# A change to a kernel

A Trainium2 kernel in raw Bass. Each change is traced through the code before it is run; then its result is given, and at the end why.

## The inputs

From the reference program:

~~~python
kernel_name = 'mk_gps_d1_gnn_r8_34b063'
~~~

The reference program's inputs, by name, type and shape:

~~~text
x: float32 [6250, 256]
src: int32 [206250]
dst: int32 [206250]
L0_gnn_W: float32 [256, 256]
L0_gnn_b: float32 [256]
L0_mix_w_qkv: float32 [1536, 256]
L0_mix_w_out: float32 [256, 512]
L0_mix_b_out: float32 [256]
L0_ffn_gate_w: float32 [256, 8]
L0_ffn_gate_b: float32 [8]
L0_ffn_w1: float32 [8, 256, 1024]
L0_ffn_b1: float32 [8, 1024]
L0_ffn_w2: float32 [8, 1024, 256]
L0_ffn_b2: float32 [8, 256]
~~~

## The kernel

This version passes the check below. Parts that the changes do not touch are left out, as marked.

~~~python
import concourse.bass as bass
import numpy as np
from concourse import mybir
from collections import namedtuple
from contextlib import ExitStack
F32 = mybir.dt.float32
F32R = mybir.dt.float32r
F16 = mybir.dt.float16
BF16 = mybir.dt.bfloat16
I32 = mybir.dt.int32
ALU = mybir.AluOpType
ACT = mybir.ActivationFunctionType
AX = mybir.AxisListType
P = 128
N = 6250
D = 256
DC = D // P
E = 206250
NB = -(-N // P)
NPAD = NB * P
# ... lines 21 to 37 left out
SLOT = 64
TILES = P // 2
CHUNK = 16
CG = CHUNK // 4
CHUNKS = TILES // CHUNK
GROUP = 4
SLOTS = TILES // GROUP
# ... lines 45 to 50 left out
NE = 8
# ... lines 52 to 60 left out
NQ = NB // 2
EPS = 1e-5
KV_C = 22
H_LATE = {KV_C: (21, 22, 23, *range(24, 35)), KV_C + 1: (*range(35, 40), *range(9)), NQ: (9, 10, 11, *range(40, NB))}
H_POOL = range(12, 21)
N_LATE = sum(len(t) for t in H_LATE.values())
H_TILES = 3
N_TILES = N_LATE - len(H_LATE[NQ]) + H_TILES
HPLACES = (0, 2)
# ... lines 70 to 73 left out
EB = 7
# ... lines 75 to 82 left out
DG = D + NE
GROUPS = ((0, CT // 2), (CT // 2, CT // 4), (CT // 2 + CT // 4, CT - CT // 2 - CT // 4))
UPS = len(GROUPS) * FC
Y_STEPS = 2
NY = 4
# ... lines 88 to 94 stand in the diff
        return ctx.enter_context(nc.sbuf_tensor(name, shape, dt))
    def sem(name):
        return ctx.enter_context(nc.semaphore(name))
    def dram(name, shape, dt=F32):
        return nc.dram_tensor(name, shape, dt, kind="Internal").ap()
    src_pad = dram("src_pad", (E + SLOT,), I32)
# ... lines 101 to 106 stand in the diff
    reg_a = room(early, "reg_a", [P, NB * D])
    reg_c = room(early, "reg_c", [P, 8832])
    reg_e = room(early, "reg_e", [P, 4448])
# ... lines 110 to 116 left out
    reg_b = sb("reg_b", [P, NB * D])
    reg_d = sb("reg_d", [P, 3328])
    xn_all = reg_a[:, 0:NB * D].rearrange("p (t d) -> p t d", t=NB)
    ATN = NB * P // 2
    AT = [reg_a[:, k * ATN:(k + 1) * ATN].bitcast(F16).rearrange("p (h d) -> p h d", h=NB) for k in range(2)]
    HIN, LON = CHUNK * 2 * NB // 2, CHUNK * P // 2
    o = 2 * ATN
# ... lines 124 to 132 stand in the diff
    gx = [reg_b[:, 2 * WN + k * GXN:2 * WN + (k + 1) * GXN].rearrange("p (c d) -> p c d", c=CT) for k in range(2)]
# ... lines 134 to 152 left out
    for _ in range(HBUF):
# ... lines 154 to 182 left out
    slot_src = reg_d[:, 0:NB * SLOT].bitcast(I32).rearrange("p (b j) -> p b j", b=NB)
# ... lines 184 to 190 left out
    v_sb = reg_e[:, 3104:4128].rearrange("p (m d) -> p m d", m=2)
# ... lines 192 to 197 stand in the diff
    mix_inv = reg_e[:, 2560:2560 + DG]
# ... lines 199 to 203 left out
    iota_k = sb("iota_k", [P, SLOT])
    ident = sb("ident", [P, P])
# ... lines 206 to 220 left out
    row_f, row_i = sb("row_f", [P, NB]), sb("row_i", [P, NB], I32)
# ... lines 222 to 227 stand in the diff
    x_idx = sb("x_idx", [P, 1], I32)
# ... lines 229 to 232 left out
    deg_rs = sb("deg_rs", [P, NB])
# ... lines 234 to 236 left out
    norm_bc, gnn_b_bc = sb("norm_bc", [P, D]), sb("gnn_b_bc", [P, D])
    mix_bc, b_out_bc = sb("mix_bc", [P, DG]), sb("b_out_bc", [P, D])
    gate_w_sb = sb("gate_w_sb", [P, DC, NE])
    gate_b_bc = sb("gate_b_bc", [P, NE])
# ... lines 241 to 263 left out
        for _ in range(n - 1):
# ... lines 265 to 275 left out
    bank = [ctx.enter_context(nc.psum_tensor(f"bank{k}", [P, 512], F32)) for k in range(8)]
# ... lines 277 to 286 left out
    agg_ps = bank[0:2]
    tile_ps = [bank[k] for k in (2, 5, 6, 3)]
# ... lines 289 to 294 left out
    total_ps = bank[2][:, 3 * NE:4 * NE]
# ... lines 296 to 302 stand in the diff
    edge_set, end_ready, degin_set, degT_ready, more_set, more_out = (
        sem(n) for n in ("edge_set", "end_ready", "degin_set", "degT_ready", "more_set", "more_out"))
    slots_in, key_int = sem("slots_in"), sem("key_int")
# ... lines 306 to 309 left out
    deg_set = sem("deg_set")
# ... lines 311 to 329 stand in the diff
    unit_set, unit_hi, unit_lo = sem("unit_set"), sem("unit_hi"), sem("unit_lo")
# ... lines 331 to 335 left out
    fin_mix, fin_relu, fin_ss, fin_nr, fin_var, fin_sd2, fin_xn2, fin_xn2T, fin_xn2T_out, fin_xn2_hi, fin_xn2_lo = (
        sem(n) for n in ("fin_mix", "fin_relu", "fin_ss", "fin_nr", "fin_var", "fin_sd2", "fin_xn2",
                         "fin_xn2T", "fin_xn2T_out", "fin_xn2_hi", "fin_xn2_lo"))
    fin_gate, tok_st, out_st = sem("fin_gate"), sem("tok_st"), sem("out_st")
    route_d, route_exp, route_hot, route_cum, slot_hot, slot_used, inv_added = (
        sem(n) for n in ("route_d", "route_exp", "route_hot", "route_cum", "slot_hot", "slot_used", "inv_added"))
# ... lines 342 to 348 left out
        sem(n) for n in ("xT_ready", "xT_hi_set", "xT_lo_set", "up_ready", "hid_full_set", "hid_hi_set", "hid_lo_set"))
    down_ready, y_read, y_scaled, y_dve, y_fixed, y_ready = (
        sem(n) for n in ("down_ready", "y_read", "y_scaled", "y_dve", "y_fixed", "y_ready"))
# ... lines 352 to 366 left out
        first = next(places)
        for _ in range(n - 1):
# ... lines 369 to 374 left out
    last_fin = Finish(
        one(D), halves(place_of(D)), one(D), one(D), one(D), one(TOKW), halves(reg_c[:, 0:D]),
        halves(reg_c[:, D:2 * D]), [place_of(D)], *(place_of(1) for _ in range(6)), [place_of(6)], one(2),
        bank[3][:, 0:D].rearrange("p (m d) -> p m d", m=1), halves(bank[5][:, 0:D]))
    rooms = iter(range(2 * D, LON))
    def of_three(n):
        at = [next(rooms) for _ in range(3 * n)]
# ... lines 382 to 391 left out
    def fin_of(q):
# ... lines 393 to 399 stand in the diff
        def pairs(with_rounds):
            if ahead:
                ahead()
                blocks(with_rounds)
            def pair(q):
                gnn(q * 2 + 3, 1, lambda place: first(q, place), with_rounds)
                gnn(q * 2 + 4, 0, lambda place: second(q, place), with_rounds)
            pair(0)
            with eng.Fori(1, NQ - 2) as q:
                pair(q)
            pair(NQ - 2)
        if not ahead:
            blocks(True)
        all_rounds = eng.value_load(more_at[0:1, NB:NB + 1], min_val=0, max_val=XMAX)
# ... lines 414 to 420 stand in the diff
        pair(0)
        with eng.Fori(0, KV_C // 2 - 1) as i:
            pair(i * 2 + 1, 1)
            pair(i * 2 + 2, 0)
# ... lines 425 to 430 stand in the diff
        return isinstance(b, int) and b == n
    def blocks_of(q):
        return 1 if isinstance(q, int) and q == NQ else 2
    def head_cols(h):
        return slice(h * INNER, (h + 1) * INNER)
    def apart(eng):
        eng.sem_inc(passed, 1)
# ... lines 438 to 445 left out
    def sum_part(s):
        return range((s - 1) * NB // (SLOTS - 1), s * NB // (SLOTS - 1)) if s else range(0)
    def last_block(b):
        return fixed(b, NB - 1)
    def h_tiles(q, half):
        first = sum(len(t) for p, t in H_LATE.items() if p < q)
# ... lines 452 to 463 left out
    def if_filled(eng, count, g, work, signals, also=None):
# ... lines 465 to 476 left out
        t0, n = GROUPS[g]
# ... lines 478 to 485 left out
    def _(sp):
# ... lines 487 to 507 left out
        sp.dma_start(wq[:, :, :], wv[:, 0:IC, :]).then_inc(w_in2, 16)
# ... lines 509 to 517 stand in the diff
                n = LAST if rows is x_bias or rows is out else P
            rows = rows[ds(first, n), :]
# ... lines 520 to 584 left out
    def _(pool):
# ... lines 586 to 601 left out
        for half in range(2):
            at = slice(half * DH, (half + 1) * DH)
            g.memset(center[at, at], -1.0 / DH).then_inc(pool_c, 1)
        pool.wait_ge(pool_c, 9)
# ... lines 606 to 616 stand in the diff
        mark(utri[:, :], ALU.is_gt, 0, 1.0, [[-1, P]], 1).then_inc(consts, 1)
        mark(valid[:, :], ALU.is_gt, LAST, 0.0, [[0, 1]], -1).then_inc(consts, 1)
        mark(next_row[:, :], ALU.not_equal, -1, 1.0, [[-1, P]], 1).then_inc(consts, 1)
# ... lines 620 to 640 left out
        def chain(ins):
            n_edge[0] += 1
            ins.then_inc(edge_pool, 1)
            pool.wait_ge(edge_pool, n_edge[0])
# ... lines 645 to 684 left out
        def more(b, rounds):
            def work(r):
# ... lines 687 to 699 left out
                g.indirect_dma_start(out=x_src[:, :], out_offset=None, in_=src_table,
                                     in_offset=bass.IndirectOffsetOnAxis(ap=x_idx[:, 0:1], axis=0)
                                     ).then_inc(x_in_s, 16)
            more_rounds(pool, rounds, work)
        def h_part(tiles):
# ... lines 705 to 712 stand in the diff
        g.dma_start(x_bias[:, :], b_out.rearrange("(a d) -> a d", a=1).to_broadcast([N, D]), accum_op=ALU.add
# ... lines 714 to 719 left out
        def gnn(b, k, fin, with_rounds=True):
            if with_rounds and not fixed(b, 0):
# ... lines 722 to 728 stand in the diff
        pool.wait_ge(out_st, 16 * (NQ + 2))
# ... lines 730 to 733 left out
        def take(k, c, sem_in):
            nc.gpsimd.indirect_dma_start(out=gx[k][:, c, :], out_offset=None, in_=tok_rows[:, :],
                                         in_offset=bass.IndirectOffsetOnAxis(ap=take_idx[k][:, c:c + 1], axis=0),
# ... lines 737 to 803 left out
    def _(act):
# ... lines 805 to 890 left out
        def kv_pair(q, k, rows=0):
# ... lines 892 to 915 left out
        def roots():
            act.wait_ge(deg_set, 1)
            a.activation(deg_sd[:, :], deg[:, :], ACT.Sqrt, scale=HSCALE ** 2).then_inc(deg_rt, 1)
            act.wait_ge(degin_set, 2)
            a.activation(in_sd[:, :], rin[:, :], ACT.Sqrt, scale=HSCALE ** 2).then_inc(deg_rt, 1)
# ... lines 921 to 927 stand in the diff
# ... lines 928 to 989 left out
        def gnn(b, k, fin, with_rounds=True):
            if fixed(b, 1):
                act.wait_ge(h_pool, len(H_POOL))
                act.wait_ge(more_out, 1)
                act.wait_ge(deg_ok, 2)
            for s in range(SLOTS):
                act.wait_ge(tile_ready, b * SLOTS + s + 1)
                apart(act)
                tile_evac(k, s, s % len(tile_ps)).then_inc(tile_out, 1)
                if s == 2 and not last_block(b):
                    key_evac(b + 1, 1 - k)
                if fin:
                    fin(s)
            if not fixed(b, 0):
                more(b - 1, 1 - k, rounds_of(act, b - 1) if with_rounds else None)
        def prepare(b, s):
            if (b, s) == (0, 9):
                act.wait_ge(mix_prep, MIX["r_ready"])
                for m in range(2):
                    ins = a.activation(r_sb[:, 2 * m:2 * m + 2, :].rearrange("p c d -> p (c d)"), r_ps[m][:, :],
                                       ACT.Copy, scale=1.0 / N)
# ... lines 1011 to 1017 stand in the diff
                act.wait_ge(mix_prep, MIX["mix_max"])
                a.activation(mix_bc[:, :], mix_bc[:, :], ACT.Sqrt).then_inc(mix_prep, 1)
# ... lines 1020 to 1030 stand in the diff
                    ins = a.activation(o.junk[m], o.relu[:, m, :], ACT.Square, accum_out=o.ss[:, m:m + 1])
                ins.then_inc(fin_ss, 1)
            if s == 11:
                act.wait_ge(fin_ss, q + 1)
                a.activation(o.nr[:, 0:w], o.ss[:, 0:w], ACT.Sqrt).then_inc(fin_nr, 1)
        def second(q, s):
            w, o = blocks_of(q), fin_of(q)
            if s == 3:
                act.wait_ge(fin_var, q + 1)
                a.activation(o.sd2[:, 0:w], o.mv[:, 0:w, 1], ACT.Sqrt, bias=eps[:, :]).then_inc(fin_sd2, 1)
            if s == 4:
                act.wait_ge(fin_xn2, q + 1)
                a.activation(o.xn2_hl[:, 0, 0:w, :], o.tok[:, 0:w, 0:D], ACT.Copy, scale=HSCALE).then_inc(fin_xn2_hi, 1)
            if s == 11:
                act.wait_ge(fin_xn2T, q + 1)
                a.activation(o.xn2T[:, :, 0:w, :], o.tp_ps[:, :, 0:w, :], ACT.Copy).then_inc(fin_xn2T_out, 1)
            if s == 15:
                exps(q)
# ... lines 1049 to 1054 left out
        def tail():
# ... lines 1056 to 1065 left out
            for s in (3, 4, 11):
# ... lines 1067 to 1073 stand in the diff
        def high_rows(e, ps):
# ... lines 1075 to 1124 left out
    def _(pe):
        t_ = nc.tensor
# ... lines 1127 to 1167 left out
        def early_steps():
# ... lines 1169 to 1175 stand in the diff
            pe.wait_ge(head_set, 1)
# ... lines 1177 to 1212 left out
        def thirds(out_ps, m, right, left=xnT_t):
# ... lines 1214 to 1281 left out
        def block_keys(b, k):
            pe.wait_ge(key_set, b + 1)
            keys_T(key_t[k][:, 0, :], key_t[k][:, 1, :]).then_inc(key_ready, 1)
        def late_pair(q, k):
            def beside(n):
# ... lines 1287 to 1294 left out
                if (q, n) == (NQ - 1, 0):
                    block_keys(0, 0)
                    pe.wait_ge(more_set, 1)
# ... lines 1298 to 1304 stand in the diff
            if (b, s) == (0, 5):
# ... lines 1306 to 1322 left out
        def build(c, s, bk):
            for i in range(GROUP):
                ins = t_.matmul(tile_ps[bk][:, i * 2 * NB:(i + 1) * 2 * NB], lo_ring[c][:, s % CG * GROUP + i, :],
                                hi_ring[c][:, s % CG * GROUP + i, :], start=True, stop=True)
            return ins
# ... lines 1328 to 1334 stand in the diff
            def work(r):
                pe.wait_ge(x_key, r + 1)
# ... lines 1337 to 1347 left out
                pe.wait_ge(x_tile_out, r * SLOTS + SLOTS)
                apart(pe)
# ... lines 1350 to 1385 stand in the diff
                if fixed(q, 0):
                    pe.wait_ge(mix_prep, MIX["mix_set"])
                pe.wait_ge(xT_ld, (q + 1) * 16)
                for m in range(w):
                    ins = thirds(o.mix_ps[:, m, :], m, lambda l, c: mix_hl[:, l, c, 0:D], o.xnT)
                ins.then_inc(fin_mix, 1)
            if s == 14 and not first_pair(q):
                place(q - 1)
# ... lines 1394 to 1416 left out
        def count(q, w=2, o=pair_route):
            pe.wait_ge(route_hot, q + 1)
            for m in range(w):
                t_.matmul(o.cum_ps[:, m, :], utri16[:, :], o.hot[:, m, :], start=True, stop=False)
                for j in range(m):
                    t_.matmul(o.cum_ps[:, m, :], ones16[:, :], o.hot[:, j, :], start=False, stop=False)
                ins = t_.matmul(o.cum_ps[:, m, :], ones16[:, :], routed[:, :], start=False, stop=True)
            ins.then_inc(route_cum, 1)
        def place(q, w=2, o=pair_route):
            pe.wait_ge(slot_hot, q + 1)
            for m in range(w):
                ins = t_.matmul(inv_ps, o.low_hot[:, m, :], o.high_val[:, m, :], start=(m == 0), stop=(m == w - 1))
            ins.then_inc(slot_used, 1)
# ... lines 1430 to 1460 left out
            busy(30)
# ... lines 1462 to 1468 stand in the diff
                    pe.wait_ge(gx_first[p], 32)
# ... lines 1470 to 1524 left out
    def _(dve):
        v_ = nc.vector
        n_pre = [0]
        def link(ins):
            n_pre[0] += 1
            ins.then_inc(dve_pre, 1)
            dve.wait_ge(dve_pre, n_pre[0])
# ... lines 1532 to 1635 left out
        def hist_pair(q, _=0):
# ... lines 1637 to 1650 left out
        def block_ends():
            dve.wait_ge(end_ready, 1)
            v_.tensor_tensor(deg_in[:, :], end_ps, edge_0[:, 0:NB], ALU.subtract).then_inc(degin_set, 1)
# ... lines 1654 to 1672 stand in the diff
            if k == 0:
# ... lines 1674 to 1699 left out
        def late_pair(q, _):
# ... lines 1701 to 1718 left out
            if q == NQ:
                h_low(q, 0)
                mix_input()
                chunk(0, 2, 2).then_inc(tiles_set, 1)
                h_low(q, 1)
# ... lines 1724 to 1741 stand in the diff
                dve.wait_ge(x_in_s, r * 16 + 16)
                left = deg_k[:, ds(b, 1)]
# ... lines 1744 to 1756 left out
                for c in range(CHUNKS):
                    if c:
                        dve.wait_ge(x_tile, r * SLOTS + c * CG)
                    g0 = c * CHUNK
# ... lines 1761 to 1767 stand in the diff
                        dve.wait_ge(tile_ready, b * SLOTS)
                    chunk(k, CHUNKS - 1, RING - 1).then_inc(tiles_set, 1)
                elif not fixed(b, NB - 1):
                    if c == 1:
                        dve.wait_ge(key_out, b + 2)
                    dve.wait_ge(tile_ready, b * SLOTS + c * CG)
# ... lines 1774 to 1792 stand in the diff
# ... lines 1793 to 1800 left out
        def prepare(b, c):
# ... lines 1802 to 1815 left out
            if (b, c) == (2, 3):
# ... lines 1817 to 1828 stand in the diff
                else:
                    dve.sem_inc(fin_dve, ROUTE_STEPS)
                n[0] = ROUTE_STEPS
            if c == 3:
                if not first_pair(q) and not fixed(q, NQ):
                    add_slots(q - 1)
                if not fixed(q, NQ):
                    mix_rows(q)
# ... lines 1837 to 1853 left out
        def mix_rows(q):
            w, o = blocks_of(q), fin_of(q)
            dve.wait_ge(fin_mix, q + 1)
            step(v_.tensor_tensor(o.mixed[:, 0:w, :], o.mix_ps[:, 0:w, :],
# ... lines 1858 to 1867 stand in the diff
                dve.wait_ge(fin_sd2, q + 1)
                step(v_.reciprocal(o.rstd[:, 0:w], o.sd2[:, 0:w]), q)
                for m in range(w):
                    ins = v_.tensor_scalar(o.tok[:, m, 0:D], o.tok[:, m, D:2 * D], o.mv[:, m, 0:1], o.rstd[:, m:m + 1],
                                           ALU.subtract, ALU.mult)
                ins.then_inc(fin_xn2, 1)
            if c == 1:
                dve.wait_ge(fin_xn2_hi, q + 1)
                v_.scalar_tensor_tensor(o.xn2_hl[:, 1, 0:w, :], o.tok[:, 0:w, 0:D], HSCALE, o.xn2_hl[:, 0, 0:w, :],
                                        ALU.mult, ALU.subtract).then_inc(fin_xn2_lo, 1)
# ... lines 1878 to 1897 left out
        def add_slots(p):
            dve.wait_ge(inv_added, p + 1)
            dve.wait_ge(slot_used, p + 2)
            v_.tensor_tensor(inv_acc[:, :], inv_acc[:, :], inv_ps, ALU.add).then_inc(inv_added, 1)
        def route(p, q, w=2, o=pair_route):
# ... lines 1903 to 1929 left out
        def tail():
# ... lines 1931 to 1944 left out
# ... lines 1945 to 1951 stand in the diff
            n_inv[0] += 1
            ins.then_inc(inv_dve, 1)
            dve.wait_ge(inv_dve, n_inv[0])
# ... lines 1955 to 2052 left out
~~~

## The check

Each version is built for the chip and then run in the instruction-level simulator with its race detector on. The run must end, and the outputs must be finite and agree with the reference within bounds. A version can fail by a data race, a semaphore race, a deadlock, NaN or inf, wrong values, a read of memory that it has not written, or a refusal by the build. The simulator fills memory that was never written with NaN and refuses most reads of bytes that still belong to an earlier tile. The race detector takes semaphore waits and drains, with what follows from them, as order. Queue order serves between TensorE's matmuls and transposes, except in the row-tile case below; on another engine it does not order a compute instruction's write after an earlier compute instruction's read, whatever the distance. It also counts as data races, when nothing orders them, two engines on one PSUM bank and 32-partition quadrant, reads included; two matmuls from different row tiles of one tiling mode into one bank and quadrant; and two Pool instructions in which different Q7 cores both read or both write the same 16 partitions, the cores being counted from each operand's start partition. A wait on an engine's compute instruction covers its earlier compute instructions. Most reads of SBUF or PSUM bytes last written under another tensor's name are refused, padding included.

## Change 1, to the kernel above

~~~diff
--- before.py
+++ after.py
@@ -88,7 +88,25 @@
 NH = 4
 XB = 6
 XB_ROWS = 250
+GATHERED = (7, 15)
+GB = 2 * len(GATHERED)
+GROUNDS = 56
+GACC = 2
+GSPACE = 28
+HG = 7
+H_GROUPS = (3, 4, 0, 2, 5, 6, 1)
+DENSE = [b for b in range(NB) if b // 2 not in GATHERED]
+AT_POS = {b: p for p, b in enumerate(DENSE)}
+assert NB % HG == 0 and HG * D <= 2048 and GROUNDS % GACC == 0 and GROUNDS <= SLOT
 ROWS_LATE = {1: 2, 2: 3}
+def finish_starts():
+    starts = []
+    for q in range(NQ - 1):
+        ready = 0 if q in GATHERED else (AT_POS[2 * q + 1] + 2) * SLOTS
+        starts.append(max([ready] + [s + GSPACE for s in starts[-1:]]))
+    assert all(s % CG == 0 for s in starts)
+    assert starts[NQ - 2] + 2 * SLOTS == len(DENSE) * SLOTS
+    return starts
 def build(nc, x, src, dst, gnn_w, gnn_b, w_qkv, w_out, b_out, gate_w, gate_b, w1, b1, w2, b2, out):
     ctx = ExitStack()
     def sb(name, shape, dt=F32):
@@ -101,6 +119,7 @@
     xnT_rows = dram("xnT_rows", ((NQ + 1) * P, 4 * D), F16)
     tok_rows = dram("tok_rows", (NPAD, TOKW))
     x_bias = dram("x_bias", (N, D))
+    h_rows = dram("h_rows", (NPAD, D))
     early = ExitStack()
     def room(stack, name, shape, dt=F32):
         return stack.enter_context(nc.sbuf_tensor(name, shape, dt, side="right"))
@@ -124,9 +143,15 @@
     hi_ring = [reg_a[:, o + k * HIN:o + (k + 1) * HIN].bitcast(F16).rearrange("p (t v) -> p t v", t=CHUNK)
                for k in range(RING + 1)]
     o += (RING + 1) * HIN
+    acc = [[[reg_a[:, o + ((g * 2 + m) * GACC + k) * D:o + ((g * 2 + m) * GACC + k + 1) * D] for k in range(GACC)]
+            for m in range(2)] for g in range(2)]
+    o += 4 * GACC * D
+    gat_row = reg_a[:, o:o + 2 * SLOT].bitcast(I32).rearrange("p (m j) -> p m j", m=2)
+    gat_pad = reg_a[:, o + 2 * SLOT:o + 4 * SLOT].rearrange("p (m j) -> p m j", m=2)
+    o += 4 * SLOT
     assert o <= NB * D
     WN = DC * FF
-    h_all = reg_b[:, :].bitcast(F16).rearrange("p (t d) -> p t d", t=NB)
+    h_all = reg_b[:, :].bitcast(F16).rearrange("p (l t d) -> p l t d", l=2, t=NB)
     w1_raw = reg_b[:, 0:WN].rearrange("p (c f) -> p c f", c=DC)
     w2_raw = reg_b[:, WN:2 * WN].rearrange("p (f d) -> p f d", f=FC)
     GXN = CT * TOKW
@@ -192,6 +217,7 @@
     r_sb = reg_e[:, 0:1024].rearrange("p (c d) -> p c d", c=IC)
     bd_sb = reg_e[:, 2048:2560].rearrange("p (c d) -> p c d", c=IC)
     g_s, relu_h, mixed = (reg_e[:, k * 2 * D:(k + 1) * 2 * D].rearrange("p (m d) -> p m d", m=2) for k in range(1, 4))
+    g_alt = reg_e[:, 0:2 * D].rearrange("p (m d) -> p m d", m=2)
     tok_t = reg_e[:, 2048:2048 + 2 * TOKW].rearrange("p (m d) -> p m d", m=2)
     mix_f = reg_e[:, 1024:1024 + DC * DG].rearrange("p (c d) -> p c d", c=DC)
     mix_sq = reg_e[:, 1552:1552 + DG].bitcast(BF16).rearrange("p (c d) -> p c d", c=DC)
@@ -222,6 +248,7 @@
     row_e, row_less = sb("row_e", [P, NB]), sb("row_less", [P, NB])
     edge_0, edge_i = sb("edge_0", [P, NB + 1]), sb("edge_i", [P, NB], I32)
     deg_in, deg_k = sb("deg_in", [P, NB]), sb("deg_k", [P, NB])
+    slots_free = sb("slots_free", [NB, 1])
     most, most_i, more_r = sb("most", [NB, 1]), sb("most_i", [NB, 1], I32), sb("more_r", [NB, 1])
     more_at = sb("more_at", [1, 64], I32)
     in_sd, rin = sb("in_sd", [P, NB]), sb("rin", [P, NB])
@@ -296,7 +323,7 @@
     cum_ps = bank[4][:, 384:384 + 2 * NE].rearrange("p (m e) -> p m e", m=2)
     pads_set, src_in, head_in, pad_src = sem("pads_set"), sem("src_in"), sem("head_in"), sem("pad_src")
     consts, x_in, w_in, pool_c = sem("consts"), [sem(f"x_in{g}") for g in range(4)], sem("w_in"), sem("pool_c")
-    w_in2, ident_set, wkv_in = sem("w_in2"), sem("ident_set"), sem("wkv_in")
+    w_in2, wkv_in = sem("w_in2"), sem("wkv_in")
     head_set, head_cnt, row_set, rows_in = (
         sem("head_set"), sem("head_cnt"), sem("row_set"), sem("rows_in"))
     rows_ok, sums_set = sem("rows_ok"), sem("sums_set")
@@ -311,19 +338,21 @@
     ln_act, ln_var, ln_rec, ln_bias, xn_set = (sem(n) for n in ("ln_act", "ln_var", "ln_rec", "ln_bias", "xn_set"))
     edge_pool = sem("edge_pool")
     h_hi, h_lo, h_pool = sem("h_hi"), sem("h_lo"), sem("h_pool")
-    dve_pre, b_in, gw_in = sem("dve_pre"), sem("b_in"), sem("gw_in")
+    dve_pre, gw_in = sem("dve_pre"), sem("gw_in")
     xnT_set, hw_ready, hw_out = sem("xnT_set"), sem("hw_ready"), sem("hw_out")
     passed, base_set, kv_v = sem("passed"), sem("base_set"), sem("kv_v")
     key_set, key_ready, key_out, tiles_set, tile_ready, tile_out = (
         sem(n) for n in ("key_set", "key_ready", "key_out", "tiles_set", "tile_ready", "tile_out"))
     agg_done, agg_out = sem("agg_done"), sem("agg_out")
-    x_pool, x_in_s, x_dve, x_key, x_keyT, x_keyT_out, x_tiles, x_tile, x_tile_out, x_done = (
-        sem(n) for n in ("x_pool", "x_in_s", "x_dve", "x_key", "x_keyT", "x_keyT_out", "x_tiles", "x_tile",
-                         "x_tile_out", "x_done"))
+    h_stored, idx_set, acc_out = sem("h_stored"), sem("idx_set"), sem("acc_out")
+    x_done = sem("x_done")
+    either = [sem(f"round_or_gather{n}") for n in range(9)]
+    x_pool, x_in_s, x_dve, x_key, x_keyT, x_keyT_out, x_tiles, x_tile, x_tile_out = either
+    acc_in = [[[either[(g * 2 + m) * GACC + k] for k in range(GACC)] for m in range(2)] for g in range(2)]
+    sparse_dve = either[8]
     kvT_ready, kvT_out, xnT_st = sem("kvT_ready"), sem("kvT_out"), sem("xnT_st")
     kv_ready, kv_sq, k_out, kv_dve, kv_root, v_out, dots_done = (
         sem(n) for n in ("kv_ready", "kv_sq", "k_out", "kv_dve", "kv_root", "v_out", "dots_done"))
-    bd_zero = sem("bd_zero")
     wkv_prep, mix_prep = sem("wkv_prep"), sem("mix_prep")
     WKV = {n: i + 1 for i, n in enumerate((
         "sq_set", "n2_ready", "norm_set", "norm_rt"))}
@@ -393,7 +422,12 @@
         return last_fin if isinstance(q, int) and q == NQ else pair_fin
     ds = bass.ds
     XG = [(0, 4), (4, 20), (24, 24)]
-    def main_phase(eng, gnn, prepare, first, second, tail, ahead=None):
+    starts = finish_starts()
+    gs_of = [g_s if q in (0, NQ - 2, NQ - 1) or q % 2 == 0 else g_alt for q in range(NQ)]
+    def active(p, s):
+        at = p * SLOTS + s
+        return [(q, at - starts[q]) for q in range(NQ - 1) if 0 <= at - starts[q] < 2 * SLOTS]
+    def main_phase(eng, gnn, prepare, first, second, tail, sparse, ahead=None):
         def blocks(with_rounds):
             for b in range(3):
                 gnn(b, b % 2, lambda place: prepare(b, place), with_rounds)
@@ -414,7 +448,10 @@
         with eng.If(all_rounds > 0):
             pairs(True)
         with eng.Else():
-            pairs(False)
+            if ahead:
+                ahead()
+                blocks(False)
+            sparse()
         tail()
     def kv_phase(eng, early_steps, pair, late_pair):
         early_steps()
@@ -425,6 +462,12 @@
         pair(KV_C - 1, 1)
         for i in range(KV_C, NQ + 1):
             late_pair(i, i % 2)
+    def finish_slot(first, second, p, s):
+        for q, at in active(p, s):
+            if at < SLOTS:
+                first(q, at)
+            else:
+                second(q, at - SLOTS)
     def first_pair(q):
         return isinstance(q, int) and q == 0
     def fixed(b, n):
@@ -509,9 +552,9 @@
         sp.dma_start(x_bias.rearrange("(p j) d -> p (j d)", p=XB_ROWS), x.rearrange("(p j) d -> p (j d)", p=XB_ROWS)
                      ).then_inc(xb_in, 16)
         sp.dma_start(gate_w_sb[:, :, :], gate_w.rearrange("(c p) d -> p c d", p=P)).then_inc(w_in2, 16)
-        sp.dma_start(gnn_b_bc[:, :], gnn_b.rearrange("(a d) -> a d", a=1).to_broadcast([P, D])).then_inc(b_in, 16)
-        sp.dma_start(b_out_bc[:, :], b_out.rearrange("(a d) -> a d", a=1).to_broadcast([P, D])).then_inc(b_in, 16)
-        sp.dma_start(gate_b_bc[:, :], gate_b.rearrange("(a d) -> a d", a=1).to_broadcast([P, NE])).then_inc(b_in, 16)
+        sp.dma_start(gnn_b_bc[:, :], gnn_b.rearrange("(a d) -> a d", a=1).to_broadcast([P, D])).then_inc(w_in2, 16)
+        sp.dma_start(b_out_bc[:, :], b_out.rearrange("(a d) -> a d", a=1).to_broadcast([P, D])).then_inc(w_in2, 16)
+        sp.dma_start(gate_b_bc[:, :], gate_b.rearrange("(a d) -> a d", a=1).to_broadcast([P, NE])).then_inc(w_in2, 16)
         def pair_rows(rows, q):
             first, n = q * (2 * P), 2 * P
             if blocks_of(q) == 1:
@@ -606,11 +649,16 @@
         def mark(out_, op, base, fill, pattern, mult):
             return g.affine_select(out=out_, in_=out_, compare_op=op, fill=fill, base=base, pattern=pattern,
                                    channel_multiplier=mult)
-        mark(ident[:, :], ALU.not_equal, 0, 1.0, [[-1, P]], 1).then_inc(ident_set, 1)
+        mark(ident[:, :], ALU.not_equal, 0, 1.0, [[-1, P]], 1).then_inc(pool_c, 1)
         mark(center, ALU.not_equal, 0, 1.0 - 1.0 / DH, [[-1, P]], 1).then_inc(pool_c, 1)
-        pool.wait_ge(ident_set, 1)
+        pool.wait_ge(pool_c, 10)
         g.tensor_copy(ident16[:, :], ident[:, :]).then_inc(consts, 1)
         g.memset(eps[:, :], EPS).then_inc(consts, 1)
+        g.memset(slots_free[:, :], float(SLOT - 1)).then_inc(pool_c, 1)
+        pool.wait_ge(pool_c, 12)
+        for n, b in enumerate(b for b in range(NB) if b not in AT_POS):
+            mark(slots_free[:, :], ALU.not_equal, -b, float(2 * SLOT - 1 - GROUNDS), [[0, 1]], 1).then_inc(pool_c, 1)
+            pool.wait_ge(pool_c, 13 + n)
         g.iota(node_2[:, :], pattern=[[2 * P, NB]], base=-1, channel_multiplier=2,
                allow_small_or_imprecise_dtypes=True).then_inc(consts, 1)
         mark(fold, ALU.not_equal, 0, 1.0, [[-1, LOW]], 1).then_inc(consts, 1)
@@ -705,8 +753,8 @@
             for t in tiles:
                 left = h_left[:, t % 2, :]
                 chain(g.tensor_scalar(left, xn_all[:, t, :], deg_rs[:, t:t + 1], None, ALU.mult))
-                chain(g.tensor_copy(h_all[:, t, 0:D], left))
-                g.tensor_tensor(h_all[:, t, D:2 * D], left, h_all[:, t, 0:D], ALU.subtract).then_inc(h_pool, 1)
+                chain(g.tensor_copy(h_all[:, 0, t, :], left))
+                g.tensor_tensor(h_all[:, 1, t, :], left, h_all[:, 0, t, :], ALU.subtract).then_inc(h_pool, 1)
                 if t > H_POOL[0]:
                     pool.wait_ge(h_pool, t - H_POOL[0])
         pool.wait_ge(xb_in, 16)
@@ -722,7 +770,39 @@
                 more(b - 1, rounds_of(pool, b - 1))
         def tail():
             more(NB - 1, rounds_of(pool, NB - 1))
-        main_phase(pool, gnn, lambda b, s: None, lambda q, s: None, lambda q, s: None, tail)
+        def sparse():
+            rows = h_rows.rearrange("(p t) d -> p t d", t=NB)
+            pool.wait_ge(h_lo, 14)
+            for n, t0 in enumerate(HG * i for i in H_GROUPS):
+                if n == 2:
+                    pool.wait_ge(h_lo, 26)
+                if n == 4:
+                    pool.wait_ge(h_lo, N_LATE)
+                g.dma_start(out=rows[:, t0:t0 + HG, :], in_=h_all[:, 0, t0:t0 + HG, :]).then_inc(h_stored, 16)
+            pool.wait_ge(h_stored, 16 * NB // HG)
+            for t0 in (HG * i for i in H_GROUPS):
+                g.dma_start(out=rows[:, t0:t0 + HG, :], in_=h_all[:, 1, t0:t0 + HG, :], accum_op=ALU.add
+                            ).then_inc(h_stored, 16)
+            pool.wait_ge(h_stored, 2 * 16 * NB // HG)
+            landed = [[[0] * GACC for m in range(2)] for _ in range(2)]
+            for i, q in enumerate(GATHERED):
+                pool.wait_ge(idx_set, i + 1)
+                if i >= 2:
+                    pool.wait_ge(acc_out, 2 * i - 2)
+                for j in range(GROUNDS):
+                    for m in range(2):
+                        k = j % GACC
+                        if j >= GACC:
+                            pool.wait_ge(acc_in[i % 2][m][k], 16 * landed[i % 2][m][k])
+                        at = bass.IndirectOffsetOnAxis(ap=slot_src[:, 2 * q + m, j:j + 1], axis=0)
+                        if j < GACC:
+                            ins = g.indirect_dma_start(out=acc[i % 2][m][k], out_offset=None, in_=h_rows, in_offset=at)
+                        else:
+                            ins = g.indirect_dma_start(out=acc[i % 2][m][k], out_offset=None, in_=h_rows, in_offset=at,
+                                                       compute_op=ALU.add)
+                        ins.then_inc(acc_in[i % 2][m][k], 16)
+                        landed[i % 2][m][k] += 1
+        main_phase(pool, gnn, lambda b, s: None, lambda q, s: None, lambda q, s: None, tail, sparse)
         pool.wait_ge(agg_done, NB)
         pool.wait_ge(inv_set, 1)
         pool.wait_ge(tok_st, 16 * (NQ + 2))
@@ -921,7 +1001,7 @@
         def h_high(q, half):
             for _, t in h_tiles(q, half):
                 act.wait_ge(hw_out, t + 1)
-                a.activation(h_all[:, t, 0:D], xn_all[:, t, :], ACT.Copy, scale=deg_rs[:, t:t + 1]).then_inc(h_hi, 1)
+                a.activation(h_all[:, 0, t, :], xn_all[:, t, :], ACT.Copy, scale=deg_rs[:, t:t + 1]).then_inc(h_hi, 1)
         def late_pair(q, k):
             kv_pair(q, k)
             if q == KV_C:
@@ -1011,7 +1091,7 @@
                 ins.then_inc(mix_prep, 1)
             if (b, s) == (1, 3):
                 act.wait_ge(mix_prep, MIX["m_ready"])
-                act.wait_ge(w_in2, 32)
+                act.wait_ge(w_in2, 80)
                 a.activation(mix_f[:, :, 0:D], m_ps[:, :].rearrange("p (c d) -> p c d", c=DC), ACT.Copy)
                 a.activation(mix_f[:, :, D:DG], gate_w_sb[:, :, :], ACT.Copy).then_inc(mix_prep, 1)
             if (b, s) == (2, 1):
@@ -1020,11 +1100,11 @@
             if (b, s) == (2, 8):
                 act.wait_ge(mix_prep, MIX["mix_unit"])
                 a.activation(mix_hl[:, 0], mix_f, ACT.Copy, scale=HSCALE).then_inc(mix_prep, 1)
-        def first(q, s):
+        def first(q, s, gs=None):
             w, o = blocks_of(q), fin_of(q)
             if s == 8:
                 act.wait_ge(fin_scaled, q * 2 + 2)
-                a.activation(o.relu[:, 0:w, :], o.g[:, 0:w, :], ACT.Relu).then_inc(fin_relu, 1)
+                a.activation(o.relu[:, 0:w, :], (o.g if gs is None else gs)[:, 0:w, :], ACT.Relu).then_inc(fin_relu, 1)
             if s == 9:
                 act.wait_ge(fin_relu, q + 1)
                 for m in range(w):
@@ -1067,7 +1147,14 @@
                 second(NQ, s)
             high_w1(0)
             exps(NQ - 1, last_route)
-        main_phase(act, gnn, prepare, first, second, tail)
+        def sparse():
+            act.wait_ge(tile_out, 3 * SLOTS + len(tile_ps))
+            act.sem_inc(tile_out, GB * SLOTS)
+            act.wait_ge(key_out, 4)
+            act.sem_inc(key_out, GB)
+            for p in range(3, len(DENSE)):
+                gnn(p + GB, p % 2, lambda s: finish_slot(lambda q, at: first(q, at, gs_of[q]), second, p, s), False)
+        main_phase(act, gnn, prepare, first, second, tail, sparse)
         def high_w2(e):
             act.wait_ge(w2_in, (e + 1) * 16)
             a.activation(w2_hi[:, :, :], w2_raw, ACT.Copy).then_inc(w2_hi_set, 1)
@@ -1169,7 +1256,7 @@
             pe.wait_ge(consts, 3)
             t_.matmul(hist_ps, zeros16[:, 0:2 * LOW], zeros16[:, 0:HIGH], start=True, stop=False)
             pe.wait_ge(consts, 6)
-            pe.wait_ge(pool_c, 10)
+            pe.wait_ge(pool_c, 11)
             pe.wait_ge(wkv_in, 16)
             for n in range(4):
                 weights(n)
@@ -1298,7 +1385,7 @@
                     t_.matmul(more_ps, more_r[:, :], utri[0:NB, 0:NB], start=True, stop=True).then_inc(degT_ready, 1)
             kv_pair(q, k, beside)
         kv_phase(pe, early_steps, hist_pair, late_pair)
-        pe.wait_ge(w_in2, 32)
+        pe.wait_ge(w_in2, 80)
         def prepare(b, s):
             if (b, s) == (0, 2):
                 pe.wait_ge(mix_prep, MIX["bd_set"])
@@ -1328,7 +1415,7 @@
         def sum_up(k, parts, first=False, last=False):
             for h in parts:
                 for half in range(2):
-                    ins = t_.matmul(agg_ps[k][:, 0:D], AT[k][:, h, :], h_all[:, h, half * D:(half + 1) * D],
+                    ins = t_.matmul(agg_ps[k][:, 0:D], AT[k][:, h, :], h_all[:, half, h, :],
                                     start=(first and h + half == 0), stop=(last and h == NB - 1 and half == 1))
             return ins
         def more(b, k, rounds):
@@ -1350,36 +1437,37 @@
                 sum_up(k, range(NB)).then_inc(x_done, 1)
             more_rounds(pe, rounds, work)
             t_.matmul(agg_ps[k][:, 0:2], zeros16[:, 0:P], zeros16[:, 0:2], start=False, stop=True).then_inc(agg_done, 1)
+        def gnn_slot(b, k, s, fin, with_rounds):
+            if s % CG == 0:
+                pe.wait_ge(tiles_set, b * CHUNKS + (s // CG + 1))
+            pe.wait_ge(tile_out, b * SLOTS + (s + 1))
+            apart(pe)
+            build(s // CG, s, s % len(tile_ps)).then_inc(tile_ready, 1)
+            if s == 2 and not last_block(b):
+                fin(-1)
+                block_keys(b + 1, 1 - k)
+            if not fixed(b, 0) and sum_part(s):
+                if s == 1:
+                    pe.wait_ge(tile_out, b * SLOTS + len(tile_ps))
+                    apart(pe)
+                    pe.wait_ge(agg_out, b)
+                    apart(pe)
+                    if fixed(b, 1):
+                        pe.wait_ge(h_lo, N_LATE)
+                        pe.wait_ge(h_pool, len(H_POOL))
+                ins = sum_up(1 - k, sum_part(s), True, not with_rounds)
+                if s == SLOTS - 1 and not with_rounds:
+                    ins.then_inc(agg_done, 1)
+            fin(s)
         def gnn(b, k, fin, with_rounds=True):
             for s in range(SLOTS):
-                if s % CG == 0:
-                    pe.wait_ge(tiles_set, b * CHUNKS + (s // CG + 1))
-                pe.wait_ge(tile_out, b * SLOTS + (s + 1))
-                apart(pe)
-                build(s // CG, s, s % len(tile_ps)).then_inc(tile_ready, 1)
-                if s == 2 and not last_block(b):
-                    if k == 0:
-                        fin(-1)
-                    block_keys(b + 1, 1 - k)
-                if not fixed(b, 0) and sum_part(s):
-                    if s == 1:
-                        pe.wait_ge(tile_out, b * SLOTS + len(tile_ps))
-                        apart(pe)
-                        pe.wait_ge(agg_out, b)
-                        apart(pe)
-                        if fixed(b, 1):
-                            pe.wait_ge(h_lo, N_LATE)
-                            pe.wait_ge(h_pool, len(H_POOL))
-                    ins = sum_up(1 - k, sum_part(s), True, not with_rounds)
-                    if s == SLOTS - 1 and not with_rounds:
-                        ins.then_inc(agg_done, 1)
-                fin(s)
+                gnn_slot(b, k, s, fin, with_rounds)
             if not fixed(b, 0) and with_rounds:
                 more(b - 1, 1 - k, rounds_of(pe, b - 1))
-        def first(q, s):
+        def first(q, s, keys=None):
             w, o = blocks_of(q), fin_of(q)
             if s == 5 and not first_pair(q):
-                pe.wait_ge(key_out, min(q * 2 + 5, NB) if isinstance(q, int) else q * 2 + 5)
+                pe.wait_ge(key_out, keys or (min(q * 2 + 5, NB) if isinstance(q, int) else q * 2 + 5))
                 pe.wait_ge(inv_added, q)
                 count(q - 1)
             if s == 6:
@@ -1462,7 +1550,25 @@
         def last_sums():
             kv_sums(NQ, 0)
         pe.wait_ge(more_out, 1)
-        main_phase(pe, gnn, prepare, first, second, tail, last_sums)
+        def sparse():
+            pe.wait_ge(tile_ready, 3 * SLOTS)
+            pe.sem_inc(tile_ready, GB * SLOTS)
+            pe.wait_ge(key_ready, 4)
+            pe.sem_inc(key_ready, GB)
+            pe.wait_ge(agg_done, 2)
+            pe.sem_inc(agg_done, GB)
+            placed = 0
+            for p in range(3, len(DENSE)):
+                b = p + GB
+                def fin(s):
+                    if s == -1:
+                        pe.wait_ge(inv_added, placed + 1)
+                        return
+                    finish_slot(lambda q, at: first(q, at, min(b + (2 if s >= 2 else 1), NB)), second, p, s)
+                for s in range(SLOTS):
+                    gnn_slot(b, p % 2, s, fin, False)
+                    placed += sum(at == 14 and q > 0 for q, at in active(p, s))
+        main_phase(pe, gnn, prepare, first, second, tail, sparse, last_sums)
         def rows_T(e, k, ps):
             for p in ps:
                 if fixed(e, 0):
@@ -1654,19 +1760,20 @@
             dve.wait_ge(degin_set, 1)
             v_.tensor_scalar(rin[:, :], deg_in[:, :], 1.0, None, ALU.max).then_inc(degin_set, 1)
             v_.tensor_scalar(deg_k[:, :], deg_in[:, :], KSTEP, -KSTEP / 2, ALU.mult, ALU.add).then_inc(degin_set, 1)
-        def keys(b, k):
+        def keys(b, k, n=None):
             apart(dve)
             src_b = slot_src[:, ds(b, 1), :].rearrange("p a j -> p (a j)")
             v_.tensor_scalar(key_i[:, 0, :], src_b, P - 1, None, ALU.bitwise_and)
             v_.tensor_scalar(key_i[:, 1, :], src_b, 7, None, ALU.logical_shift_right).then_inc(key_int, 1)
-            dve.wait_ge(key_int, b + 1)
+            dve.wait_ge(key_int, (b if n is None else n) + 1)
             apart(dve)
             v_.scalar_tensor_tensor(key_t[k][:, 0, :], iota_k[:, :], deg_k[:, ds(b, 1)], key_i[:, 0, :], ALU.subtract, ALU.max)
             v_.tensor_copy(key_t[k][:, 1, :], key_i[:, 1, :]).then_inc(key_set, 1)
         def rounds():
             dve.wait_ge(degT_ready, 1)
             link(v_.tensor_reduce(out=most[:, :], in_=degT_ps, op=ALU.max, axis=AX.X))
-            link(v_.tensor_scalar(most_i[:, :], most[:, :], float(SLOT - 1), None, ALU.add))
+            dve.wait_ge(pool_c, 12 + GB)
+            link(v_.tensor_tensor(most_i[:, :], most[:, :], slots_free[:, :], ALU.add))
             link(v_.tensor_scalar(most_i[:, :], most_i[:, :], SLOT.bit_length() - 1, None, ALU.logical_shift_right))
             v_.tensor_scalar(more_r[:, :], most_i[:, :], -1.0, 0.0, ALU.add, ALU.max).then_inc(more_set, 1)
         def degrees(k):
@@ -1724,18 +1831,17 @@
         def h_low(q, half):
             for n, t in h_tiles(q, half):
                 dve.wait_ge(h_hi, n + 1)
-                v_.scalar_tensor_tensor(h_all[:, t, D:2 * D], xn_all[:, t, :], deg_rs[:, t:t + 1], h_all[:, t, 0:D],
+                v_.scalar_tensor_tensor(h_all[:, 1, t, :], xn_all[:, t, :], deg_rs[:, t:t + 1], h_all[:, 0, t, :],
                                         ALU.mult, ALU.subtract).then_inc(h_lo, 1)
         def mix_input():
             dve.wait_ge(dots_done, NB + 2)
-            v_.memset(bd_sb, 0.0).then_inc(bd_zero, 1)
-            dve.wait_ge(bd_zero, 1)
+            link(v_.memset(bd_sb, 0.0))
             for half in range(2):
                 r = slice(half * DH, (half + 1) * DH)
                 ins = v_.tensor_copy(bd_sb[r, :, r], dots_ps[r, :].rearrange("p (c d) -> p c d", c=IC)[:, :, r])
             ins.then_inc(mix_prep, 1)
         kv_phase(dve, early_steps, hist_pair, late_pair)
-        dve.wait_ge(b_in, 48)
+        dve.wait_ge(w_in2, 80)
         dve.wait_ge(more_out, 1)
         def more(b, rounds):
             def work(r):
@@ -1761,7 +1867,7 @@
                     marks(lo_ring[RING], iota_v[:, :], x_kT[:, 0, g0:g0 + CHUNK, :], ALU.is_equal)
                     marks(hi_ring[RING], iota_h[:, :], x_kT[:, 1, g0:g0 + CHUNK, :], ALU.is_equal).then_inc(x_tiles, 1)
             more_rounds(dve, rounds, work)
-        def gnn(b, k, fin, with_rounds=True):
+        def gnn(b, k, fin, with_rounds=True, key_block=None):
             for c in range(CHUNKS):
                 if c == 0:
                     if not fixed(b, 0):
@@ -1774,19 +1880,53 @@
                     chunk(1 - k, c - 1, c - 1).then_inc(tiles_set, 1)
                 if c == 1 and not fixed(b, NB - 1) and not fixed(b, NB - 2):
                     dve.wait_ge(key_ready, b + 1)
-                    keys(b + 2, k)
+                    keys(b + 2 if key_block is None else key_block, k, b + 2)
                 fin(c)
             if not fixed(b, 0):
                 more(b - 1, rounds_of(dve, b - 1) if with_rounds else None)
-        def scaled(b, k):
-            out_ = last_fin.g[:, 0, :] if fixed(b, NB - 1) else g_s[:, k, :]
-            dve.wait_ge(agg_done, b + 1)
+        def scaled(b, k, n=None, gs=g_s):
+            out_ = last_fin.g[:, 0, :] if fixed(b, NB - 1) else gs[:, k, :]
+            dve.wait_ge(agg_done, (b if n is None else n) + 1)
             apart(dve)
             v_.scalar_tensor_tensor(out_, agg_ps[k][:, 0:D], rin[:, ds(b, 1)], norm_bc[:, :], ALU.mult, ALU.mult
                                     ).then_inc(agg_out, 1)
-        def biased(q):
-            w, gs = blocks_of(q), fin_of(q).g
-            dve.wait_ge(agg_out, q * 2 + (w + 2))
+        n_sparse = [0]
+        def sparse_step(ins):
+            n_sparse[0] += 1
+            ins.then_inc(sparse_dve, 1)
+            return n_sparse[0]
+        def gathered(i, q, gs):
+            added = []
+            for m in range(2):
+                for k in range(GACC):
+                    dve.wait_ge(acc_in[i % 2][m][k], 16 * (GROUNDS // GACC) * (i // 2 + 1))
+                for k in range(1, GACC):
+                    ins = v_.tensor_tensor(acc[i % 2][m][0], acc[i % 2][m][0], acc[i % 2][m][k], ALU.add)
+                added.append(sparse_step(ins))
+            for m in range(2):
+                dve.wait_ge(sparse_dve, added[m])
+                v_.scalar_tensor_tensor(gs[:, m, :], acc[i % 2][m][0], rin[:, 2 * q + m:2 * q + m + 1], norm_bc[:, :],
+                                        ALU.mult, ALU.mult).then_inc(acc_out, 1)
+        def gather_rows(q):
+            b = 2 * q
+            shape = [P, 2, SLOT]
+            src_b = slot_src[:, b:b + 2, :]
+            def chain(ins):
+                dve.wait_ge(sparse_dve, sparse_step(ins))
+            v_.tensor_scalar(gat_row, src_b, P - 1, None, ALU.bitwise_and)
+            v_.tensor_tensor(gat_pad, iota_k[:, :].unsqueeze(1).to_broadcast(shape),
+                             deg_k[:, b:b + 2].unsqueeze(2).to_broadcast(shape), ALU.subtract)
+            chain(v_.tensor_scalar(src_b, src_b, 7, None, ALU.logical_shift_right))
+            v_.tensor_scalar(gat_pad, gat_pad, 0.0, float(2 * NPAD), ALU.is_gt, ALU.mult)
+            chain(v_.scalar_tensor_tensor(gat_row, gat_row, float(NB), src_b, ALU.mult, ALU.add))
+            chain(v_.tensor_tensor(gat_row, gat_row, gat_pad, ALU.max))
+            v_.tensor_scalar(src_b, gat_row, float(NPAD - 1), None, ALU.min).then_inc(idx_set, 1)
+        def biased(q, gs=None, done=None):
+            w, gs = blocks_of(q), fin_of(q).g if gs is None else gs
+            if done:
+                dve.wait_ge(*done)
+            else:
+                dve.wait_ge(agg_out, q * 2 + (w + 2))
             apart(dve)
             v_.tensor_tensor(gs[:, 0:w, :], gs[:, 0:w, :], gnn_b_bc[:, :].unsqueeze(1).to_broadcast([P, w, D]), ALU.add
                              ).then_inc(fin_scaled, 2)
@@ -1817,12 +1957,12 @@
                 dve.wait_ge(mix_prep, MIX["mix_hi"])
                 v_.scalar_tensor_tensor(mix_hl[:, 1], mix_f, HSCALE, mix_hl[:, 0], ALU.mult, ALU.subtract
                                         ).then_inc(mix_prep, 1)
-        def first(q, c):
+        def first(q, c, sums=None):
             w, o = blocks_of(q), fin_of(q)
-            if c == 0:
+            if c == 0 and not sums:
                 scaled(q * 2 + 1, 1)
             if c == 1:
-                biased(q)
+                biased(q, *(sums or ()))
                 n[0] = 0
                 if not first_pair(q):
                     route(q - 1, q)
@@ -1858,10 +1998,10 @@
                                   mix_bc[:, 0:D].unsqueeze(1).to_broadcast([P, w, D]), ALU.mult), q)
             dve.wait_ge(x_ld, (NQ + 2) * 16 if fixed(q, NQ) else (q + 1) * 16)
             step(v_.tensor_tensor(o.mixed[:, 0:w, :], o.mixed[:, 0:w, :], o.x[:, 0:w, :], ALU.add), q)
-        def second(q, c):
+        def second(q, c, sparse=False):
             w, o = blocks_of(q), fin_of(q)
             if c == 0:
-                if not isinstance(q, int) or q < NQ - 1:
+                if not sparse and (not isinstance(q, int) or q < NQ - 1):
                     dve.wait_ge(fin_relu, q + 1)
                     scaled(q * 2 + 2, 0)
                 n[0] = ROUTE_STEPS + MIX_STEPS
@@ -1945,7 +2085,39 @@
             choose(NQ - 1, NQ, 3, last_route)
             route(NQ - 1, NQ, 3, last_route)
             add_slots(NQ - 1)
-        main_phase(dve, gnn, prepare, first, second, tail)
+        def sparse():
+            dve.wait_ge(tiles_set, 3 * CHUNKS + CHUNKS - 1)
+            dve.sem_inc(tiles_set, GB * CHUNKS)
+            dve.wait_ge(key_set, 5)
+            dve.sem_inc(key_set, GB)
+            dve.wait_ge(key_int, 5)
+            dve.sem_inc(key_int, GB)
+            dve.wait_ge(agg_out, 3)
+            dve.sem_inc(agg_out, GB)
+            before = [max((p for p in range(q) if gs_of[p] is gs_of[q]), default=-1) for q in range(NQ)]
+            for p in range(3, len(DENSE)):
+                b = p + GB
+                def fin(c):
+                    if c == 0:
+                        of = DENSE[p - 2]
+                        dve.wait_ge(fin_relu, before[of // 2] + 1)
+                        scaled(of, of % 2, b - 2, gs_of[of // 2])
+                    if c == 2 and p - 3 < len(GATHERED):
+                        gather_rows(GATHERED[p - 3])
+                    for q, at in active(p, c * CG):
+                        if q in GATHERED:
+                            done = (acc_out, 2 * GATHERED.index(q) + 2)
+                        else:
+                            done = (agg_out, AT_POS[2 * q + 1] + GB + 3)
+                        if at == 0 and q in GATHERED:
+                            dve.wait_ge(fin_relu, before[q] + 1)
+                            gathered(GATHERED.index(q), q, gs_of[q])
+                        if at < SLOTS:
+                            first(q, at // CG, (gs_of[q], done))
+                        else:
+                            second(q, at // CG - CHUNKS, True)
+                gnn(b, p % 2, fin, False, DENSE[p + 2] if p + 2 < len(DENSE) else None)
+        main_phase(dve, gnn, prepare, first, second, tail, sparse)
         dve.wait_ge(inv_added, NQ + 1)
         n_inv = [0]
         def chain(ins):
~~~

### Trace

1. The hunks, in order.
   - Constants: `GATHERED = (7, 15)`, so blocks 14, 15, 30, 31 leave the dense path. GB=4, and `finish_starts` is new.
   - DRAM `h_rows`. Views `acc`, `gat_row`, `gat_pad` in reg_a. `h_all` is re-laid as (l, t, d).
   - `g_alt` in reg_e[0:512]. New `slots_free`.
   - Semaphores: ident_set, b_in and bd_zero go; h_stored, idx_set and acc_out come. The nine x_* semaphores are shared as acc_in and sparse_dve.
   - `main_phase`: the Else branch calls `sparse()`. `finish_slot` is added.
   - SP bias loads move to w_in2.
   - Pool: ident and slots_free marks on pool_c, then the `sparse` stores and gathers.
   - ACT, PE and DVE: waits become w_in2 80 and pool_c 11, `gnn_slot` is split out, optional arguments are added, and each gets a `sparse`.
   - DVE also gets `gathered` and `gather_rows`, which rewrites slot_src in place.

2. Do the start numbers satisfy the asserts? NB=49 and NQ=24.
   - starts[0]=(1+2)·16=48, starts[1]=80, starts[6]=240, starts[7]=268, starts[8]=max(272,296)=296.
   - starts[14]=464, starts[15]=492, starts[16]=520, starts[22]=max(688,688)=688.
   - 688+32=720, which equals 45·16. All are multiples of 4, so the build passes the asserts.

3. Does reg_a hold the new views? 2·ATN=6272. `build` indexes rings 0 to 3, and ring RING serves the rounds, so five hi rings of 784 end at 10192. acc takes 4·2·256=2048, ending at 12240. The index and pad rows take 256, ending at 12496, against 12544. The printed assert holds.

4. Do the pool_c numbers fit? Nine come first, then ident=10, center=11, slots_free=12 and four marks 13 to 16. The Pool waits 10, 12 and 13+n, PE waits 11, and DVE waits `12 + GB`=16. All are Pool increments in one sequence. For a gathered block, slots_free=71, so degree 56 gives 127>>6=1 and no extra round, while 57 gives one. This closes.

5. w_in2: wq, gate_w and the three biases give 5·16=80, and every printed waiter uses 80, the full sum. `link(v_.memset(bd_sb, 0.0))` waits on its own dve_pre count, so the removed bd_zero wait is replaced.

6. Can the shared `either` semaphores meet stray increments? The gather side runs only in the Else of `all_rounds > 0`, where no round has run. acc_in and sparse_dve therefore begin at 0. Each (group, m, k) has one DMA in flight, because `pool.wait_ge(acc_in[i % 2][m][k], 16 * landed...)` precedes the next accumulate. The Trainium skill warns that accumulating DMAs lose writes that land in between; this wait closes that. DVE waits for 16·28, the full sum of 28 gathers per accumulator.

7. Are the stores to h_rows ready?
   - Groups 3 and 4 are tiles 21–34, the first 14 late tiles.
   - Group 0 ends at tile 6, late position 14+5+7=26, matching `h_lo, 26`.
   - Groups 5, 6 and 1 follow N_LATE.
   - Group 2 holds Pool tiles 14–20. The high halves were waited on in `chain`. For t=20 the loop waits only h_pool 8, so the low half of tile 20 (increment 9) has no printed Pool wait before the second set of DMAs. Lines 714–719 are left out, so this stays open.
   - Casting and accumulating DMAs are issued from Pool, which the DMA engines allow.

8. Do the index formulas agree? h_rows row p·49+t holds node 128t+p. `gather_rows` forms (src & 127)·49 + (src >> 7), the same thing. Slots past the degree become max(…, 12544), then min 6271, the pad node at p=127, t=48. Whether its h is zero rests on left-out lines.

9. Is the counter offset sound in PE's `sparse`? It adds 64 to tile_ready after waiting for 48, 4 to key_ready and 4 to agg_done, and block p=3 becomes b=7. ACT and DVE do likewise for tile_out, key_out, tiles_set, key_set, key_int and agg_out, each after waiting on its own earlier count. `keys(..., k, b + 2)` waits on the shifted key_int. No cycle appears: gather_rows runs at p=3 and 4, idx_set needs no gather, and the gathers are consumed at slots 268 and 492, that is p=16 and p=30.

10. Is g_alt safe? It covers the first half of r_sb, and g_s covers the second. The first g_alt write is for q=1, after q=0's g_s writes, which need the mix preparation past r_sb's reads. Reuse waits `fin_relu, before[...] + 1`. This closes.

11. Are `gather_rows` dependencies ordered on DVE? In order, with b=14, the instructions are:
    - (i) `v_.tensor_scalar(gat_row, src_b, P - 1, None, ALU.bitwise_and)` reads slot_src[:, 14:16] and carries no increment.
    - (ii) `v_.tensor_tensor(gat_pad, ...)` carries no increment.
    - (iii) `chain(v_.tensor_scalar(src_b, src_b, 7, None, ALU.logical_shift_right))` writes the same slot_src[:, 14:16]. The wait inside `chain` comes after (iii) is issued.

    Does anything order (iii)'s write after (i)'s read? There is no wait, drain or `apart` between them, and (ii) touches other memory. The check states that queue order on an engine other than TensorE does not order a write after an earlier read, whatever the distance. The earlier DVE waits in `gnn` precede (i), so they do not cover it. The pair is unordered.

12. The rest of `gather_rows`: the in-place gat_pad scaling follows the wait on (iii), which covers (i) and (ii). The combine waits on itself, then the max does. The last write to src_b follows those waits. Only the (i)–(iii) pair is open, and it occurs at both calls, p=3 and p=4.

13. `gathered`: the additions into acc follow the acc_in waits, and the scaling follows `dve.wait_ge(sparse_dve, added[m])`. In `gnn`, `keys` rewrites key_i only after `key_out` of the earlier block, which follows its reads. These close.

14. Weighing: the numbers, space and counters hold where printed. The unordered shift of slot_src in place after the mask's read is met on every run that takes the Else branch, before the possible tile-20 low-half race could matter to values. The values themselves would probably come out right, but the race detector should report DVE's write against its earlier read. The forecast is a data race.

Verdict before the run: it fails with a data race (chance of passing: 17 in 100).

### Result

The version failed with a data race.

~~~text
RaceCondition: Single-core race (core 0)
READ(reg_b) without proper synchronization with prior op WRITE(reg_b) which is Pool instruction #193, but this READ is only synchronized with Pool instructions through #192. The current op is SDMA packets on SWDGE queue 0 (qPoolDynamic) engines 0,1,2,3,4,5,6,7,8,9,10,11,12,13,14,15 (#109 on engine 0).
Prior Instruction I-763 :  PL TensorTensor wait:S[edge_pool]>=33 out=[dt.float16@reg_b_set+17664:[[25088, 128], [1, 256]]] in=[dt.float32@reg_c_set+5120:[[8832, 128], [1, 256]], dt.float16@reg_b_set+5120:[[25088, 128], [1, 256]]] op=AluOpType.subtract  update:S[h_pool]++1
Current Instruction I-1256 :  PL DMACopy out=[dt.float32@h_rows_set+3584:[[12544, 128], [1, 1792]]] in=[dt.float16@reg_b_set+16128:[[25088, 128], [1, 1792]]] queue=qPoolDynamic mode=Copy oob_is_err=True cce_op=AluOpType.add single_packet=False ant_dge_precooked=False  update:S[h_stored]+=16
~~~

## Trying a fix

Step 7 left this open: Pool #193 (I-763) writes tile 20's low half, and I-1256 reads it knowing only #192. A wait for `h_pool` 9 before the accumulating stores supplies the order. Step 11's `slot_src` overwrite lacks order too; chaining the mask orders it.

~~~diff
--- before.py
+++ after.py
@@ -781,4 +781,5 @@
                 g.dma_start(out=rows[:, t0:t0 + HG, :], in_=h_all[:, 0, t0:t0 + HG, :]).then_inc(h_stored, 16)
             pool.wait_ge(h_stored, 16 * NB // HG)
+            pool.wait_ge(h_pool, len(H_POOL))
             for t0 in (HG * i for i in H_GROUPS):
                 g.dma_start(out=rows[:, t0:t0 + HG, :], in_=h_all[:, 1, t0:t0 + HG, :], accum_op=ALU.add
@@ -1914,5 +1915,5 @@
             def chain(ins):
                 dve.wait_ge(sparse_dve, sparse_step(ins))
-            v_.tensor_scalar(gat_row, src_b, P - 1, None, ALU.bitwise_and)
+            chain(v_.tensor_scalar(gat_row, src_b, P - 1, None, ALU.bitwise_and))
             v_.tensor_tensor(gat_pad, iota_k[:, :].unsqueeze(1).to_broadcast(shape),
                              deg_k[:, b:b + 2].unsqueeze(2).to_broadcast(shape), ALU.subtract)
~~~

`H_POOL` has nine tiles, each giving one `h_pool` increment, so the new wait covers #193 and cannot hang. The chained mask adds one `sparse_dve` increment per call; every wait on that semaphore uses the running `n_sparse`, so no fixed count shifts. The remaining risk is a fault later in the sparse path, such as the overlap of finishes 28 slots apart in buffers declared on left-out lines. A pass is more likely than not. Chance of passing: 77 in 100.

The patched version failed with a data race.

~~~text
PsumBankConflict: PSUM bank conflict (core 0): DVE READ(bank4) and the earlier Activation READ(bank4) both use PSUM bank 4, partitions 0-31, and nothing orders them: the earlier instruction is Activation instruction #929 and engine DVE is only synchronized with Activation instructions through #925. Two engines may not access one 2048-byte PSUM bank within the same 32-partition quadrant at the same time, reads included and whether or not their bytes overlap (here partitions 0-127 on Activation and 0-127 on DVE): the bank is one single-ported RAM per partition and the hardware does not arbitrate. On trn2 the NEFF runs to completion and NRT reports TRAINIUM_NC_ERROR_TYPE_PSUM_COLLISION (NRT_EXEC_COMPLETED_WITH_ERR, code 1004), a colliding read can return corrupted data and a colliding Activation or DVE write is mostly dropped; measured for every pairing of a PE write, an Activation read or write and a DVE read or write in one block, clean across quadrants and across banks. Order the two with a semaphore wait, or put them on different banks. (neuron-cc's scheduler fences such pairs, in a
~~~

### A second try, on top of the first

The first race is gone; a hidden one shows. The message, cut at its end, has DVE reading bank 4, synchronized through ACT #925, unordered with ACT's read #929. `cum_ps` is there; key and `inv_ps` results likely are too. With q=7, start 268, PE issues `count` at in-block slot 1 and the next keys at slot 2, so `key_evac` can meet `route`'s read. #925 is likely `exps` at slot 15; three tile evacuations later comes #929. `GSPACE = 28` caused this. `fin(-1)` must wait for `slot_hot`, as `place` already does after `count`. The same slip: starts 296 and 324 put `place` at in-block slots 6 and 2, after new keys, without awaiting their evacuation. Waiting there for `key_out` also orders `add_slots`.

~~~diff
--- before.py
+++ after.py
@@ -1480,4 +1480,6 @@
                 ins.then_inc(fin_mix, 1)
             if s == 14 and not first_pair(q):
+                if keys:
+                    pe.wait_ge(key_out, keys)
                 place(q - 1)
         def second(q, s):
@@ -1559,5 +1561,5 @@
             pe.wait_ge(agg_done, 2)
             pe.sem_inc(agg_done, GB)
-            placed = 0
+            placed = counted = 0
             for p in range(3, len(DENSE)):
                 b = p + GB
@@ -1565,4 +1567,6 @@
                     if s == -1:
                         pe.wait_ge(inv_added, placed + 1)
+                        if counted:
+                            pe.wait_ge(slot_hot, counted)
                         return
                     finish_slot(lambda q, at: first(q, at, min(b + (2 if s >= 2 else 1), NB)), second, p, s)
@@ -1570,4 +1574,5 @@
                     gnn_slot(b, p % 2, s, fin, False)
                     placed += sum(at == 14 and q > 0 for q, at in active(p, s))
+                    counted += sum(at == 5 and q > 0 for q, at in active(p, s))
         main_phase(pe, gnn, prepare, first, second, tail, sparse, last_sums)
         def rows_T(e, k, ps):
~~~

`counted` equals the number of finished `count` calls, so its wait puts `route`'s reads before the next keys. `key_out` puts the key evacuation before `place`. Both awaited steps depend only on PE work already issued, so no cycle is apparent. The shifted key total still ends at 49. The risk is another bank or buffer on left-out lines that relied on finishes 32 slots apart; a pass is somewhat more likely than not. Chance of passing: 66 in 100.

The patched version passed the check.

The last run confirms both h_pool and bank-4 cures on the simulator, not on a chip. The key and `inv_ps` placement is a guess at left-out lines, and that `slot_hot` comes after `route`'s reads of `cum_ps` rests on left-out lines too. The `slot_hot` wait gives up overlap of new keys with `route`. The chained mask and `place` wait were not tested alone. The second try's "depend only on PE work already issued" is too strong: at q=7 the DVE calls `route` only after `gathered`, which waits for Pool's gathers. The first try's "every wait on that semaphore" is false: `pe.wait_ge(x_tile_out, r * SLOTS + SLOTS)` shares it, in the branch not taken.

## Why change 1 failed

By the check, a wait on the write, or on a later compute instruction of its engine, orders it before its reader, and one PSUM bank and quadrant needs order between two engines' reads too. Before, `pe.wait_ge(h_pool, len(H_POOL))` guarded the low halves for PE's sums, a wait that the new Pool DMAs lacked, and pairs of whole blocks fixed where `count` and `place` fell between keys. The Trainium skill's PSUM page reports such collisions on trn2; these runs do not show whether the first race would give stale data on a chip.

The trace in hindsight. The outcome was foretold, but from another pair than either reported. Step 11 decided it with "The pair is unordered", on `gather_rows`; no message names that pair, and the first try chained it together with the other cure, so the runs do not settle it.

Step 14 is false in "should report DVE's write against its earlier read": the first message names a Pool write and a Pool DMA. It ranked that fault below, as "the possible tile-20 low-half race". Step 7 had it, left open for lines not printed, and the message settles the doubt.

No step saw the bank-4 fault. Step 2 worked out starts such as 268 and 296 only for the asserts; these, and 324 after them, also move `count` and `place` against the key evacuation at slot 2.

To carry over. When a change adds a DMA that reads what an engine's loop wrote, count the loop's increments against the largest value waited on before that DMA. A loop that waits one iteration behind leaves its last write unordered unless a later wait, on that write or on a later compute instruction of its engine, or an explicit drain covers it; this holds even for a DMA issued from the same engine. When a change moves work to other slots, recheck each order that its old place in the block supplied, PSUM banks included.
